# Per-superbatch hand-off of the one-hot tiles from the vector engine to the tensor engine in the edge loop

A Trainium2 kernel in raw Bass, reviewed for correctness before it was run.

## The reference

~~~python
import numpy as np
import jax
import jax.numpy as jnp
def _softmax(x, axis=-1):
    return jax.nn.softmax(x, axis=axis)
def _gelu(x):
    return jax.nn.gelu(x, approximate=True)
def _silu(x):
    return jax.nn.silu(x)
def _sigmoid(x):
    return jax.nn.sigmoid(x)
def _layernorm(x, axis=-1, eps=1e-05):
    m = jnp.mean(x, axis=axis, keepdims=True)
    v = jnp.var(x, axis=axis, keepdims=True)
    return (x - m) / jnp.sqrt(v + eps)
def _scatter_add(tgt, idx, src, axis=0):
    return tgt.at[idx].add(src)
def _segment_sum(src, seg, n):
    return jax.ops.segment_sum(src, seg, n)
kernel_name = 'mk_gnn_resnorm_d2_gnn_r32_619fd0'
def setup_inputs(seed: int=0):
    np.random.seed(seed)
    _w = jnp.asarray
    def _rec_inputs():
        import jax
        import jax.numpy as jnp
        _gk = jax.random.key(seed)
        x = -0.000202 + 1 * jax.random.normal(jax.random.fold_in(_gk, 1), (3125, 128), jnp.float32)
        src = jax.random.randint(jax.random.fold_in(_gk, 2), (100000,), 0, 3125, jnp.int32)
        dst = jax.random.randint(jax.random.fold_in(_gk, 3), (100000,), 0, 3125, jnp.int32)
        _o = jnp.argsort(dst, stable=True)
        src = src[_o]
        dst = dst[_o]
        edge_weight = jax.random.uniform(jax.random.fold_in(_gk, 13), (100000,), jnp.float32, 0.0, 1)
        return (x, src, dst, edge_weight)
    x, src, dst, edge_weight = _rec_inputs()
    def _L0_gnn_setup():
        import jax, jax.numpy as jnp
        import numpy as np
        N_NODES = 50000
        N_EDGES = 25000
        HID = 128
        key = jax.random.key(seed)
        ks = jax.random.split(key, 10)
        s_msg = 1.0 / np.sqrt(2 * HID + 1)
        s_u1 = 1.0 / np.sqrt(2 * HID)
        s_u2 = 1.0 / np.sqrt(HID)
        return {'z': jax.random.normal(ks[0], (N_NODES, HID), dtype=jnp.float32), 'edge_weight': jax.random.uniform(ks[1], (N_EDGES,), dtype=jnp.float32), 'edge_src': jax.random.randint(ks[2], (N_EDGES,), 0, N_NODES), 'edge_dst': jax.random.randint(ks[3], (N_EDGES,), 0, N_NODES), 'Wm': jax.random.normal(ks[4], (2 * HID + 1, HID), dtype=jnp.float32) * s_msg, 'bm': jax.random.normal(ks[5], (HID,), dtype=jnp.float32) * s_msg, 'W1': jax.random.normal(ks[6], (2 * HID, HID), dtype=jnp.float32) * s_u1, 'b1': jax.random.normal(ks[7], (HID,), dtype=jnp.float32) * s_u1, 'W2': jax.random.normal(ks[8], (HID, HID), dtype=jnp.float32) * s_u2, 'b2': jax.random.normal(ks[9], (HID,), dtype=jnp.float32) * s_u2}
    _L0_gnn_all = _L0_gnn_setup()
    _L0_gnn_in = {k: v for k, v in _L0_gnn_all.items() if k in ('Wm', 'bm', 'W1', 'b1', 'W2', 'b2')}
    del _L0_gnn_all
    def _L1_gnn_setup():
        import jax, jax.numpy as jnp
        import numpy as np
        N_NODES = 50000
        N_EDGES = 25000
        IN_CH, HID_CH, OUT_CH = (128, 256, 128)
        def _glorot(key, shape):
            fan_in, fan_out = (shape[1], shape[0])
            lim = float(np.sqrt(6.0 / (fan_in + fan_out)))
            return jax.random.uniform(key, shape, jnp.float32, -lim, lim)
        def _sage_conv(x, src, dst, Wl, bl, Wr, n_nodes):
            msg = x[src]
            agg = jax.ops.segment_sum(msg, dst, num_segments=n_nodes)
            deg = jax.ops.segment_sum(jnp.ones((src.shape[0],), x.dtype), dst, num_segments=n_nodes)
            mean = agg / jnp.maximum(deg, 1.0)[:, None]
            return mean @ Wl.T + bl + x @ Wr.T
        key = jax.random.key(seed)
        ks = jax.random.split(key, 8)
        x = jax.random.normal(ks[0], (N_NODES, IN_CH), jnp.float32)
        edge_index = jax.random.randint(ks[1], (2, N_EDGES), 0, N_NODES, jnp.int64)
        return {'x': x, 'edge_index': edge_index, 'W1l': _glorot(ks[2], (HID_CH, IN_CH)), 'b1l': jnp.zeros((HID_CH,), jnp.float32), 'W1r': _glorot(ks[3], (HID_CH, IN_CH)), 'W2l': _glorot(ks[4], (OUT_CH, HID_CH)), 'b2l': jnp.zeros((OUT_CH,), jnp.float32), 'W2r': _glorot(ks[5], (OUT_CH, HID_CH))}
    _L1_gnn_all = _L1_gnn_setup()
    _L1_gnn_in = {k: v for k, v in _L1_gnn_all.items() if k in ('W1l', 'b1l', 'W1r', 'W2l', 'b2l', 'W2r')}
    del _L1_gnn_all
    return {'x': x, 'src': src, 'dst': dst, 'edge_weight': edge_weight, 'L0_gnn_Wm': _L0_gnn_in['Wm'], 'L0_gnn_bm': _L0_gnn_in['bm'], 'L0_gnn_W1': _L0_gnn_in['W1'], 'L0_gnn_b1': _L0_gnn_in['b1'], 'L0_gnn_W2': _L0_gnn_in['W2'], 'L0_gnn_b2': _L0_gnn_in['b2'], 'L1_gnn_W1l': _L1_gnn_in['W1l'], 'L1_gnn_b1l': _L1_gnn_in['b1l'], 'L1_gnn_W1r': _L1_gnn_in['W1r'], 'L1_gnn_W2l': _L1_gnn_in['W2l'], 'L1_gnn_b2l': _L1_gnn_in['b2l'], 'L1_gnn_W2r': _L1_gnn_in['W2r']}
def reference(x, src, dst, edge_weight, L0_gnn_Wm, L0_gnn_bm, L0_gnn_W1, L0_gnn_b1, L0_gnn_W2, L0_gnn_b2, L1_gnn_W1l, L1_gnn_b1l, L1_gnn_W1r, L1_gnn_W2l, L1_gnn_b2l, L1_gnn_W2r):
    import jax
    import jax.numpy as jnp
    def _L0_gnn_ref(z, edge_weight, edge_src, edge_dst, Wm, bm, W1, b1, W2, b2):
        import jax, jax.numpy as jnp
        import numpy as np
        N_NODES = 50000
        N_EDGES = 25000
        HID = 128
        n, H = z.shape
        Wd, Ws, ww = (Wm[:H], Wm[H:2 * H], Wm[2 * H])
        msgs = z[edge_dst] @ Wd + z[edge_src] @ Ws + edge_weight[:, None] * ww[None, :] + bm
        agg = jax.ops.segment_max(msgs, edge_dst, num_segments=n)
        deg = jax.ops.segment_sum(jnp.ones_like(edge_weight), edge_dst, num_segments=n)
        agg = jnp.where(deg[:, None] > 0, agg, jnp.zeros((), dtype=z.dtype))
        W1a, W1b = (W1[:H], W1[H:])
        hidden = jax.nn.relu(z @ W1a + agg @ W1b + b1)
        return hidden @ W2 + b2
    def _L1_gnn_ref(x, edge_index, W1l, b1l, W1r, W2l, b2l, W2r):
        import jax, jax.numpy as jnp
        import numpy as np
        N_NODES = 50000
        N_EDGES = 25000
        IN_CH, HID_CH, OUT_CH = (128, 256, 128)
        def _glorot(key, shape):
            fan_in, fan_out = (shape[1], shape[0])
            lim = float(np.sqrt(6.0 / (fan_in + fan_out)))
            return jax.random.uniform(key, shape, jnp.float32, -lim, lim)
        def _sage_conv(x, src, dst, Wl, bl, Wr, n_nodes):
            msg = x[src]
            agg = jax.ops.segment_sum(msg, dst, num_segments=n_nodes)
            deg = jax.ops.segment_sum(jnp.ones((src.shape[0],), x.dtype), dst, num_segments=n_nodes)
            mean = agg / jnp.maximum(deg, 1.0)[:, None]
            return mean @ Wl.T + bl + x @ Wr.T
        src, dst = (edge_index[0], edge_index[1])
        n = x.shape[0]
        h = _sage_conv(x, src, dst, W1l, b1l, W1r, n)
        h = jax.nn.relu(h)
        out = _sage_conv(h, src, dst, W2l, b2l, W2r, n)
        return out
    edge_index = jnp.stack([src, dst])
    x = _layernorm(x + _L0_gnn_ref(x, edge_weight, src, dst, L0_gnn_Wm, L0_gnn_bm, L0_gnn_W1, L0_gnn_b1, L0_gnn_W2, L0_gnn_b2), axis=-1)
    x = _layernorm(x + _L1_gnn_ref(x, edge_index, L1_gnn_W1l, L1_gnn_b1l, L1_gnn_W1r, L1_gnn_W2l, L1_gnn_b2l, L1_gnn_W2r), axis=-1)
    return x
_drawn_inputs = setup_inputs
def setup_inputs(seed=0):
    import zlib
    import numpy as np
    out = dict(_drawn_inputs(seed))
    spreads = {'L1_gnn_b1l': (0.0, 0.1), 'L1_gnn_b2l': (0.0, 0.1)}
    factors = {'edge_weight': 8.0}
    for name, (base, spread) in spreads.items():
        noise = np.random.default_rng([zlib.crc32(name.encode()), seed]).standard_normal(out[name].shape)
        drawn = base * np.exp(spread * noise) if base else spread * noise
        out[name] = jnp.asarray(drawn.astype(out[name].dtype))
    for name, factor in factors.items():
        out[name] = (out[name] * factor).astype(out[name].dtype)
    return out
~~~

## The kernel before

This version passed the check below.

Parts that the change does not touch are left out, as marked.

~~~python
import concourse.bass as bass
from concourse import mybir
from contextlib import ExitStack
P = 128
N = 3125
F = 128
HID2 = 256
E = 100000
NT = -(-N // P)
LASTN = N - (NT - 1) * P
SB = 256
NS = -(-E // SB)
LASTE = E - (NS - 1) * SB
NG = -(-NS // 2)
BB = -(-NS // P)
BLAST = NS - (BB - 1) * P
EW = 2 * NG * SB
W = 13
COLS = NT * W
AW = N + W
AWORDS = NT * AW // 2
HR = 4
GR = 4
RAW = 5
MR = 2
WR = 2
RC = 16
XG = 4
NX = -(-NT // XG)
NODST = 4095
BIG = 1.7e38
EPS = 1e-5
SLACK = 32
NBL = -(-N // 512)
LATE = NT - 3
ROWS = 4
LOAD = 8
STEP = -(-P // ROWS)
OWN = tuple(range(STEP + 6, NG - 2, STEP))
MERGED = 22 * P
ORDER = (0, 1, 2, 3, 4, 5, 6)
PAIRS = [(t, min(2, NT - t)) for j in ORDER for t in range(4 * j, min(4 * j + 4, NT), 2)]
PAIR_STARTS = [t for t, m in PAIRS]
SOURCES = [h for t, m in PAIRS for h in range(t, t + m)]
CHUNKS = ((0, 4), (4, 8), (8, 12), (12, 16), (16, 19), (19, 22), (22, NT))
MOST = 18
CR = 8
WIDE = 8
PICKS = ((33, 19), (47, 33), (61, 47), (75, 61), (89, 75), (103, 89), (117, 103), (131, 117), (145, 131))
PICKED = tuple(g for g, _ in PICKS)
SPLITS = ((11, 0, 8), (13, 8, 16), (15, 16, 24), (16, 24, NT))
HOTS = 4
RAWS = 3
ROW = AW // 2
SPARE = 1185
FREE = 2 * SPARE
NODES = "a source node, which is below N"
STARTS = "a superbatch's first destination node, which is below N"
# ... lines 59 to 72 left out
def plan():
    made = []
    for p in range(4):
        s = 32 * p + 38
        for q in range(p):
            made.append((s, p, 4 * q, 4 * q + 4, True))
            s += 2
        s = max(s, 32 * p + 49)
        for j in range(p + 1):
            made.append((s, j, 4 * p, 4 * p + 4, j == 0))
            s += 2
    for j in range(4):
        made.append((162 + j, j, 16, 18, j == 0))
    for q in range(4):
        made.append((166 + 2 * q, 4, 4 * q, 4 * q + 4, True))
    for j in range(4):
        made.append((177 + j, j, 18, 20, j == 0))
    made.append((181, 4, 16, 20, True))
    for n, q in enumerate((4, 0, 1, 2, 3)):
        made.append((183 + n, 5, 4 * q, 4 * q + 4, n > 0))
    for j in range(6):
        made.append((190 + j, j, 20, LATE, j == 0))
    return made
PIECES = plan()
LOADS = [c for c, p in enumerate(PIECES) if p[4]]
DEGREES = [(32 * p + 61 + i, p, 9 * i, min(9 * i + 9, NT)) for p in range(4) for i in range(3)]
DEGREES += [(174, 4, 0, 8), (175, 4, 8, 16), (176, 4, 16, NT), (188, 5, 0, NT), (NG + 3, 6, 0, NT)]
DEGREE_SLOTS = [k for k, _, _, h1 in DEGREES if h1 == NT]
DRAIN = ((NG + 2, 0, 4), (NG + 5, 4, 8), (NG + 6, 8, 12), (NG + 8, 12, 18), (NG + 9, 18, LATE))
def landings(g):
    return sum(0 if i in PICKED else 4 - (i in OWN) for i in range(g % GR, g + 1, GR))
def hots(k):
    return [(i, h) for i, (g, a) in enumerate(PICKS) if a <= k < g
            for h in range(NT * (k - a) // (g - a), NT * (k - a + 1) // (g - a))]
def supers(g):
    return range(2 * g, min(2 * g + 2, NS))
def edges(g):
    return len(supers(g)) * SB
def gnn_kernel(nc, x, src, dst, w, Wm, bm, W1, b1, W2, b2, W1lT, b1l, W1rT, W2lT, b2l, W2rT, out):
    f32, i32, bf16, f16, f32r = mybir.dt.float32, mybir.dt.int32, mybir.dt.bfloat16, mybir.dt.float16, mybir.dt.float32r
    ALU, ACT = mybir.AluOpType, mybir.ActivationFunctionType
    def dram(name, shape, dt=f32):
        return nc.dram_tensor(name, shape, dt, kind="Internal").ap()
# ... lines 116 to 127 left out
    with ctx:
        def sb(name, shape, dt=f32):
            return ctx.enter_context(nc.sbuf_tensor(name, shape, dt))
        def sem(name):
            return ctx.enter_context(nc.semaphore(name))
# ... lines 133 to 194 left out
        AREA = 15776
        area_at = -(-nc.sbuf_base // 32) * 32
        area = sb("area", [P, AREA])
        (aggT, xr0, xTt, _, tmp, hT, pt, zr, xr1, edge,
         src_n, lo_n, key_n, key3_n, key2_n, gring, hot_l, hot_d, hot_x, S, St, mask, sel, i_key, i_hi, i_rel, quad, raw_w) = carve(
            area,
            (f32, AW), (f32, F), (f32, P), (bf16, P), (f32, P), (f32, P), (bf16, 3, F), (f32, 2, P), (f32, P), (bf16, WR, 512),
            (i32, 2, NS), (f32, 2, NS), (f32, 2, NS), (bf16, 2, 2 * NG), (bf16, NS + 1),
            (f32, GR * 4, F),
            (bf16, HR, 2, P), (bf16, HR, 2, COLS), (bf16, HR, NT + 1),
            (f32, 2, 512), (f32, 512), (bf16, MR, 512), (f32, 2, 2, 2, W),
            (f16, COLS + 1), (bf16, NT + 1), (bf16, W + 1), (bf16, 4, 3 * F), (f32, 1024))
        raw_l = raw_w.rearrange("p (a b) -> p a b", b=512)
        far = [aggT[:, FREE + 256 * i:FREE + 256 * i + 256].bitcast(bf16).rearrange("p (a e) -> p a e", e=P) for i in range(RAWS)]
# ... lines 209 to 231 left out
        G_AT = AW + 5 * F + 512 + 2 * HID2
        RING_AT = G_AT + NT * 3 * F // 2
# ... lines 234 to 271 left out
        bank = [ctx.enter_context(nc.psum_tensor(f"bank{i}", [P, 512], f32)) for i in range(8)]
# ... lines 273 to 300 left out
        t_ps, scanned, sT_ps, st_sb = sem("t_ps"), sem("scanned"), sem("sT_ps"), sem("st_sb")
        made, picked, ae_ps, ae_sb = sem("made"), sem("picked"), sem("ae_ps"), sem("ae_sb")
        l_xr, xr_ps, xr_sb = [sem(f"l_xr{i}") for i in range(2)], sem("xr_ps"), sem("xr_sb")
        deg_ps, deg_sb, scale_sb, scale_st = (sem(n) for n in ("deg_ps", "deg_sb", "scale_sb", "scale_st"))
# ... lines 305 to 324 left out
        IN, LANDED = 96, 32
        PE_RUN, ACT_RUN, DVE_RUN = 2 * NS, NS, 3 * NS + 1
        PE_TILE, ACT_TILE, DVE_TILE = (5, 3, 0), (4, 2, 1), (7, 2, 5)
        DVE_COUNT = 3 * NS + 5
# ... lines 329 to 341 left out
        def tiled(table, t, m):
            return table[t * P:(t + m) * P, :].rearrange("(t p) f -> p t f", p=P)
        def slots(k, off):
            return k - off if 0 <= k - off < NG else None
        def tiles(k, off, late=0):
            return [t for t in range(NT) if turn(t) + off + (late if t >= NT - 2 else 0) == k]
        def last_tile(k, off, late):
            return [t for t in range(NT) if turn(t) + off + (late if t == NT - 1 else 0) == k]
        SLOTS = NG + 5 + 17
# ... lines 351 to 362 left out
        LAST = len(CHUNKS)
        @block.sync
        def _(sp):
# ... lines 366 to 424 left out
            def usual():
# ... lines 426 to 479 left out
                for k in range(NG + 5):
# ... lines 481 to 496 left out
                    for n, c in enumerate(LOADS):
                        if PIECES[c][0] - 1 == k:
                            load_quad(n, len([t for t in range(NT) if turn(t) + 12 <= k]))
                sp.wait_ge(made, NS)
                sp.wait_ge(picked, NG)
                sp.wait_ge(t_ps, NG)
                sp.wait_ge(x1_st, 32 * 20)
                for i, (a, b) in enumerate(((0, 8), (8, 16), (16, 20))):
                    sp.dma_start(gparts[:, a:b, :], tiled(parts_d, a, b - a)).then_inc(l_parts[i], 16)
                sp.wait_ge(ae_ps, NS)
                sp.wait_ge(ae_sb, NS)
                sp.wait_ge(x1_st, 32 * (NT - 2))
# ... lines 509 to 666 left out
        def _(act):
# ... lines 668 to 710 left out
            copy_raw(0)
            for n, (u, tile) in enumerate(((0, lo_n), (1, lo_n), (0, key_n), (1, key_n), (0, key3_n), (1, key3_n))):
                if n == 4:
                    copy_raw(1)
                act.wait_ge(nat_T, n + 1)
                nc.scalar.copy(tile[:, u, 0:NS], bank[(6, 7, 0, 1)[n % 4]][:, 0:NS]).then_inc(nat_sb, 1)
            act.wait_ge(nat_T, 7)
            nc.scalar.copy(key2_n[:, 0:NS], bank[0][:, 0:NS]).then_inc(nat_sb, 1)
            copy_raw(2)
            act.wait_ge(wd_T, 1)
# ... lines 721 to 729 left out
            def usual():
                starts = []
                def adjacent(g):
                    for s in supers(g):
                        if s % RC == 0:
                            starts[:] = nc.values_load_multi_w_load_instructions(
                                d0_r[:, s:min(s + RC, NS)], engines=[mybir.EngineType.Activation], min_val=0, max_val=N - 1,
                                skip_runtime_bounds_check_because=STARTS)[1]
                        at = starts[s % RC]
                        act.wait_ge(ae_ps, s + 1)
                        if s:
                            act.wait_ge(ae_sb, s)
                        nc.scalar.copy(adj[:, :, bass.ds(at, W)], A_BANK[s % 2][:, 0:COLS].rearrange("p (h w) -> p h w", w=W))
                        nc.scalar.copy(aggT[:, bass.ds(at, W)], A_BANK[s % 2][:, 384:384 + W]).then_inc(ae_sb, 1)
                def messages(g):
# ... lines 745 to 800 left out
                for k in range(SLOTS):
                    if k == 3:
                        copy_raw(4)
                    if slots(k, 2) is not None:
                        adjacent(k - 2)
                    if slots(k, 1) is not None:
                        messages(k - 1)
                    for n, (at, h0, h1) in enumerate(SPLITS):
# ... lines 809 to 897 left out
        def _(pool):
# ... lines 899 to 905 left out
            def gathers(g):
# ... lines 907 to 912 left out
                elif g >= GR:
                    pool.wait_ge(t_ps, g - GR + 1)
                for s in supers(g):
                    for u in range(1 if g in OWN and s % 2 else 2):
                        pool.indirect_dma_start(gring[:, g % GR * 4 + s % 2 * 2 + u, :], None, x if g < RAW else zs_d[0:N, :],
                                                bass.IndirectOffsetOnAxis(ap=first_n[:, 2 * s + u:2 * s + u + 1] if g < 2 else src_n[:, u, s:s + 1], axis=0)).then_inc(landed[g % GR], 16)
            for g in range(RAW):
# ... lines 920 to 938 left out
            def general():
                pool.wait_ge(q_begin, 16 * 6)
                nc.gpsimd.iota(node_i[:, :], pattern=[[P, NT]], base=0, channel_multiplier=1).then_inc(q_noded, 1)
                def run(q, i, table, loads):
                    pool.wait_ge(q_in[q], i * IN + loads)
                    pool.sem_inc(q_noted, 1)
                    for u in range(2):
                        pool.indirect_dma_start(q_rows[:, u, :], None, table,
                                                bass.IndirectOffsetOnAxis(ap=q_idx[:, u:u + 1], axis=0)).then_inc(q_got[q], 16)
                def runs(q, table):
# ... lines 949 to 953 left out
                def ends(q, free):
                    for t in range(NT):
                        if t:
                            pool.wait_ge(q_dve, free(t))
                        pool.indirect_dma_start(q_e[:, :], None, run_d[0:NS * SB, :],
                                                bass.IndirectOffsetOnAxis(ap=q_end[:, t:t + 1], axis=0)).then_inc(q_ends[q], 16)
                runs(0, zs_d[0:N, :])
# ... lines 961 to 970 left out
        def _(dve):
# ... lines 972 to 987 left out
            dve.wait_ge(consts, 1)
            nc.vector.tensor_copy(i_key[:, 0:COLS], io_i[:, 0:COLS])
            nc.vector.tensor_copy(i_hi[:, 0:NT], io_i[:, 1:NT + 1])
            nc.vector.tensor_copy(i_rel[:, 0:W], io_i[:, 1:W + 1])
            nc.vector.tensor_copy(node_c[:, :], all_i[:, :])
            link(nc.vector.tensor_copy(num_f[:, :], num_i[:, :]))
            link(nc.vector.tensor_scalar(num_f[:, :], num_f[:, :], 8.0, -float(SLACK), ALU.mult, ALU.add))
            dve.wait_ge(l_src, 48)
            link(nc.vector.tensor_scalar(hi_i[:, :, :], src_i[:, :, :], 7, None, ALU.logical_shift_right))
            nc.vector.tensor_copy(hi_f[:, :, :], hi_i[:, :, :])
            dve.wait_ge(dst_f_ready, 1)
# ... lines 999 to 1013 left out
            nc.vector.tensor_reduce(count_e[:, :], ends_f[:, :, :], mybir.AxisListType.X, ALU.add)
            dve.wait_ge(l_ww, 16)
            link(nc.vector.tensor_copy(ww_p[0:1, 0, :], ww_row[0:1, :]))
            link(nc.vector.tensor_tensor(ww_res[0:1, :], ww_row[0:1, :], ww_p[0:1, 0, :], ALU.subtract))
            link(nc.vector.tensor_copy(ww_p[0:1, 1, :], ww_res[0:1, :]))
            nc.vector.tensor_tensor(ww_p[0:1, 2, :], ww_res[0:1, :], ww_p[0:1, 1, :], ALU.subtract).then_inc(ww_ready, 1)
            rows_out(0)
            dve.wait_ge(w_high, 1)
            nc.vector.tensor_tensor(res[:, 0, :], w_s[:, 0, :], wp_s[:, 0, 0, :], ALU.subtract).then_inc(w_rest, 1)
            dve.wait_ge(w_high, 2)
            nc.vector.tensor_tensor(res[:, 1:BB, :], w_s[:, 1:BB, :], wp_s[:, 0, 1:BB, :], ALU.subtract).then_inc(w_rest, 1)
            rows_out(1)
            link(nc.vector.tensor_tensor(rel[:, :, :], dst_f[:, :, :], first.broadcast_to([P, BB, SB]), ALU.subtract))
            rows_out(2)
            dve.wait_ge(w_mid, 1)
            nc.vector.tensor_tensor(wp_s[:, 2, 0, :], res[:, 0, :], wp_s[:, 1, 0, :], ALU.subtract).then_inc(w_ready0, 1)
            dve.wait_ge(src_f_ready, 1)
            nc.vector.scalar_tensor_tensor(lo_f[:, :, :], hi_f[:, :, :], -float(P), src_f[:, :, :], ALU.mult, ALU.add).then_inc(rows_ready[0], 1)
            rows_out(3)
            dve.wait_ge(w_mid, 2)
            nc.vector.tensor_tensor(wp_s[:, 2, 1:BB, :], res[:, 1:BB, :], wp_s[:, 1, 1:BB, :], ALU.subtract).then_inc(w_ready, 1)
            rows_out(4)
            nc.vector.scalar_tensor_tensor(key_f[:, :, :], hi_f[:, :, :], float(W), rel[:, :, :], ALU.mult, ALU.add).then_inc(rows_ready[1], 1)
            rows_out(5)
            nc.vector.scalar_tensor_tensor(key3_f[:, :, :], rel[:, :, :], 1.0, ends_f[:, :, :], ALU.add, ALU.mult).then_inc(rows_ready[2], 1)
            rows_out(6)
            link(nc.vector.tensor_tensor(key2_f[:, :, :], dst_f[:, :, P:SB], after.broadcast_to([P, BB, P]), ALU.is_equal))
            nc.vector.scalar_tensor_tensor(key2_f[:, :, :], hi_f[:, :, P:SB], 1.0, key2_f[:, :, :], ALU.add, ALU.mult).then_inc(rows_ready[3], 1)
            middle = dst_f[:, :, P - 1:P]
            nc.vector.tensor_tensor(bad[:, 0, :].unsqueeze(2), after, first, ALU.subtract)
            nc.vector.tensor_tensor(bad[:, 1, :].unsqueeze(2), middle, first, ALU.is_le)
            nc.vector.tensor_tensor(bad[:, 2, :].unsqueeze(2), middle, after, ALU.is_ge)
            nc.vector.tensor_tensor(bad[:, 3, :].unsqueeze(2), first, num_f[:, :].unsqueeze(2), ALU.is_lt)
            nc.vector.scalar_tensor_tensor(bad[:, 5, :].unsqueeze(2), first, 2.0 * SLACK, num_f[:, :].unsqueeze(2), ALU.subtract, ALU.is_gt)
            link(nc.vector.tensor_scalar(over[0:1, 2:3], dst_f[0:1, 0, 0:1], 0.0, None, ALU.is_gt))
            nc.vector.tensor_tensor(bad[:, 4, :], bad[:, 0, :], count_e[:, :], ALU.is_gt)
            link(nc.vector.tensor_scalar(bad[:, 0, :], bad[:, 0, :], float(W - 1), None, ALU.is_gt))
            nc.vector.tensor_reduce(over[:, 0:1], bad[:, :, 0:BB - 1], mybir.AxisListType.XY, ALU.add)
            link(nc.vector.tensor_reduce(over[0:BLAST, 1:2], bad[0:BLAST, :, BB - 1:BB], mybir.AxisListType.XY, ALU.add))
            link(nc.vector.tensor_reduce(over[:, 3:4], over[:, 0:3], mybir.AxisListType.X, ALU.add))
            nc.vector.tensor_scalar(over[:, 3:4], over[:, 3:4], 1.0, None, ALU.min).then_inc(bad_ready, 1)
            dve.wait_ge(bad_ps, 1)
            nc.vector.tensor_copy(large[0:1, 0:1], bank[4][0:1, 0:1]).then_inc(large_ready, 1)
            dve.wait_ge(wc_ps, 1)
            nc.vector.tensor_tensor(c0_c, bank[5][:, 256:257], b1_c, ALU.add)
            nc.vector.tensor_tensor(wc[:, :], bank[5][:, P:2 * P], w1a[:, :], ALU.add).then_inc(wc_sb, 1)
            dve.wait_ge(nat_sb, 7)
            def usual():
                def one_hots(g):
                    for s in supers(g):
                        if s >= HR:
                            dve.wait_ge(ae_ps, s - HR + 2)
                        r = s % HR
                        for u in range(2):
                            nc.vector.tensor_scalar(hot_l[:, r, u, :], i_key[:, 0:P], lo_n[:, u, s:s + 1], None, ALU.is_equal)
                            nc.vector.tensor_scalar(hot_d[:, r, u, :], i_key[:, 0:COLS], key_n[:, u, s:s + 1], None, ALU.is_equal)
                        nc.vector.tensor_scalar(hot_x[:, r, 0:NT], i_hi[:, 0:NT], key2_n[:, s:s + 1], None, ALU.is_equal).then_inc(made, 1)
                def pick(g):
                    if g >= 2:
                        dve.wait_ge(ae_ps, 2 * (g - 1))
                    lasts = key3_n[:, :, 2 * g:2 * g + 2].unsqueeze(3).broadcast_to([P, 2, 2, W])
                    near = i_rel[:, 0:W].unsqueeze(1).unsqueeze(1).broadcast_to([P, 2, 2, W])
                    nc.vector.tensor_tensor(sel[:, g % 2, :, :, :], near, lasts, ALU.is_equal).then_inc(picked, 1)
                def scan(g):
                    n = edges(g)
                    dve.wait_ge(t_ps, g + 1)
                    dve.wait_ge(l_mask[g % MR], 16 * (g // MR + 1))
                    if g:
                        dve.wait_ge(scanned, g)
                    nc.vector.tensor_tensor_scan(S[:, g % 2, 0:n], mask[:, g % MR, 0:n], (G_BANK if g in PICKED else T_BANK[g % 2])[:, 0:n],
                                                 S[:, (g + 1) % 2, 511:512] if g else 0.0, ALU.min, ALU.max).then_inc(scanned, 1)
                def add_piece(c, j, first):
                    a, b = span(j)
                    acc, made_by = aggT[:, a:b], (bank[0] if j == 6 else L_BANK)
                    dve.wait_ge(piece_ps, c + 1)
                    if c:
                        dve.wait_ge(acc_sb, c)
                    if first:
                        nc.vector.tensor_copy(acc, made_by[:, 0:b - a]).then_inc(acc_sb, 1)
                    else:
                        nc.vector.tensor_tensor(acc, made_by[:, 0:b - a], acc, ALU.add).then_inc(acc_sb, 1)
                def degree_row(j):
                    n, w = strips(j)
                    dve.wait_ge(deg_ps, j + 1)
                    if j in (1, 2, 6):
                        dve.wait_ge(scale_st, 16 * j)
                    nc.vector.tensor_scalar(degree_rows(j)[0:32 * n, 0:w], L_BANK[0:32 * n, 0:w], 1.0, None, ALU.max).then_inc(deg_sb, 1)
                def scale_from(j):
                    n, w = strips(j)
                    dve.wait_ge(deg_sb, j + 1)
                    rows = degree_rows(j)[0:32 * n, 0:w]
                    nc.vector.reciprocal(rows, rows).then_inc(scale_sb, 1)
                def stats(t):
                    k = size(t)
                    y = tmp[0:k, :]
                    dve.wait_ge(o_ps, t + 1)
                    if t:
                        dve.wait_ge(parts_sb, t)
                    nc.vector.tensor_tensor(y, M0[0:k, 2 * P:2 * P + F], x_rows(t)[0:k, :], ALU.add).then_inc(y_sb, 1)
                    dve.wait_ge(y_sb, t + 1)
                    link(nc.vector.tensor_tensor(y, y, b2_c[0:k, :], ALU.add))
                    link(nc.vector.bn_stats(st[0:k, 0, :], y))
                    nc.vector.bn_aggr(mv[0:k, 0, :], st[0:k, 0, :]).then_inc(var_sb, 1)
                def normed(t):
                    k = size(t)
                    dve.wait_ge(sd_sb, t + 1)
                    link(nc.vector.reciprocal(rs[0:k, 0:1], sd[0:k, 0:1]))
                    nc.vector.tensor_scalar(hid(t)[0:k, :], tmp[0:k, :], mv[0:k, 0, 0:1], rs[0:k, 0:1], ALU.subtract, ALU.mult).then_inc(x1_sb, 1)
                def three_parts(t):
                    k = size(t)
                    p, rest = (pt[0:k] if t < NT - 2 else part(t)[0:k, :].rearrange("p (a f) -> p a f", f=F)), tmp[0:k, :]
                    if t >= NT - 2:
                        dve.wait_ge(ae_ps, NS)
                    dve.wait_ge(x1_sb, t + 1)
                    link(nc.vector.tensor_copy(p[:, 0, :], hid(t)[0:k, :]))
                    link(nc.vector.tensor_tensor(rest, hid(t)[0:k, :], p[:, 0, :], ALU.subtract))
                    link(nc.vector.tensor_copy(p[:, 1, :], rest))
                    nc.vector.tensor_tensor(p[:, 2, :], rest, p[:, 1, :], ALU.subtract).then_inc(parts_sb, 1)
                def low_part(n, h0, h1):
                    dve.wait_ge(zs_high_sb, n + 1)
                    k = size(h0)
                    nc.vector.tensor_tensor(zs_low[n][0:k], zs_raw[0:k, h0:h1, :], zs_high[n][0:k].bitcast(f32), ALU.subtract).then_inc(zs_low_sb, 1)
                for k in range(SLOTS):
                    if k < NG:
                        scan(k)
                    for c, s, j, h0, h1, _ in pieces(k, 1) + pieces(k):
                        if (s if j == 5 else s + (h1 - h0) // 2 - 1) == k:
                            add_piece(c, j, j not in [p[1] for p in PIECES[:c]])
                    if slots(k, 1) is not None:
                        pick(k - 1)
                        one_hots(k - 1)
                    for t in tiles(k, 9):
                        three_parts(t)
                    for t in tiles(k, 8):
                        normed(t)
                    for t in tiles(k, 6):
                        stats(t)
                    if k in DEGREE_SLOTS[:6]:
                        degree_row(DEGREE_SLOTS.index(k))
                    if k - 1 in DEGREE_SLOTS[:6]:
                        scale_from(DEGREE_SLOTS.index(k - 1))
                    for n, (at, h0, h1) in enumerate(SPLITS):
                        if at == k:
                            low_part(n, h0, h1)
                    if k == NG + 10:
                        add_piece(len(PIECES), 6, True)
                        degree_row(6)
                        scale_from(6)
                def mean(i):
                    j = ORDER[i]
                    n = width(j)
                    dve.wait_ge(l1_ps, i + 1)
                    dve.wait_ge(l_sc[i % 2], 16 * (i // 2 + 1))
                    dve.wait_ge(acc_sb, len(PIECES) + 1)
                    m = aggT[:, 512 * j:512 * j + n]
                    link(nc.vector.tensor_tensor(m, bank[i % 3][:, 0:n], m, ALU.add))
                    nc.vector.tensor_tensor(m, m, scT[i % 2][:, 0:n], ALU.mult).then_inc(mean_sb, 1)
                def joined(i):
                    n = width(ORDER[i])
                    dve.wait_ge(h1_ps, i + 1)
                    dve.wait_ge(l_zr, 16 * (i + 1))
                    if i >= 2:
                        dve.wait_ge(gr_ps, pairs_of(i - 2)[-1] + 1)
                    dve.wait_ge(zr_ps, NT)
                    for a in range(2):
                        last = nc.vector.tensor_tensor(hB[:, i % 2, a, 0:n], bank[3 + a][:, 0:n], zrT[:, a, 0:n], ALU.add)
                    last.then_inc(h1_pre, 1)
                def split(n):
                    t, m = PAIRS[n]
                    k = size(t)
                    b = bank[5 + n % 3][0:k, 0:m * HID2].rearrange("p (t f) -> p t f", f=HID2)
                    a = x1g(n)[0:k, 0:m, :]
                    dve.wait_ge(l_x1[n % 4], 16 * (n // 4 + 1))
                    dve.wait_ge(g_high, n + 1)
                    high = g_pair(n)[:, :, 0, :].bitcast(f32)
                    nc.vector.tensor_tensor(g_pair(n)[:, :, 1, :], b[:, :, 0:F], high, ALU.subtract).then_inc(g_sb, 1)
                    nc.vector.tensor_tensor(a, b[:, :, F:2 * F], a, ALU.add).then_inc(r_sb, 1)
                def cast(u):
                    j, i = divmod(u, NT)
# ... lines 1193 to 1265 left out
            def general():
# ... lines 1267 to 1271 left out
                def run(q, i):
                    at = dve_at(q) + 1
                    dve.wait_ge(q_pe, i * 2 + (pe_at(q) + 1))
                    dve.wait_ge(q_dve, i * 3 + at)
                    nc.vector.tensor_scalar(q_on[:, :], q_mask[:, :], 0.0, None, ALU.is_gt).then_inc(q_dve, 1)
                    dve.wait_ge(q_dve, i * 3 + (at + 1))
                    m, op0, op1 = (q_mask, ALU.min, ALU.max) if q == 0 else (q_on, ALU.mult, ALU.add)
# ... lines 1279 to 1290 left out
                def count(i, n):
# ... lines 1292 to 1296 left out
                    for a, op in enumerate((ALU.is_le, ALU.is_lt)):
                        for t in range(NT):
                            last = nc.vector.tensor_scalar(q_junk[:, a * NT + t, 0:n], q_dst[:, 0:n], node[:, t:t + 1], None, op, ALU.add,
                                                           accum_out=q_acc[:, a, t:t + 1])
                    last.then_inc(q_dve, 1)
# ... lines 1302 to 1321 left out
                dve.wait_ge(q_dve, at + 1)
                nc.vector.tensor_scalar(q_has[:, :], q_scl[:, :], 1.0, None, ALU.min).then_inc(q_dve, 1)
                dve.wait_ge(q_dve, at + 2)
                nc.vector.tensor_scalar(q_scl[:, :], q_scl[:, :], 1.0, None, ALU.max).then_inc(q_dve, 1)
                dve.wait_ge(q_dve, at + 3)
                nc.vector.reciprocal(q_scl[:, :], q_scl[:, :]).then_inc(q_dve, 1)
                dve.wait_ge(q_dve, at + 4)
                nc.vector.tensor_tensor(q_scl[:, :], q_scl[:, :], q_has[:, :], ALU.mult).then_inc(q_dve, 1)
                for t in range(NT):
# ... lines 1331 to 1335 left out
                    dve.wait_ge(q_dve, at + 1)
                    nc.vector.tensor_scalar(q_a[0:k, :], q_a[0:k, :], q_has[0:k, t:t + 1], None, ALU.mult).then_inc(q_dve, 1)
                    dve.wait_ge(q_pe, pe_now + 5)
                    nc.vector.tensor_tensor(q_y[0:k, :], bank[4][0:k, 0:F], q_x[0:k, :], ALU.add).then_inc(q_dve, 1)
# ... lines 1340 to 1343 left out
                for t in range(NT):
                    k, at, pe_now = size(t), dve_at(2) - NT * 2 + 2 * t, pe_at(1) + PE_RUN + 3 * t
                    dve.wait_ge(q_ends[1], 16 * t + 16)
                    dve.wait_ge(q_tile[1], 48 * t + 16)
                    nc.vector.tensor_scalar(q_a[0:k, :], q_e[0:k, :], q_scl[0:k, t:t + 1], None, ALU.mult).then_inc(q_dve, 1)
                    dve.wait_ge(q_pe, pe_now + 3)
                    nc.vector.tensor_copy(q_o[0:k, :], bank[4][0:k, 0:F])
# ... lines 1351 to 1361 left out
        def _(pe):
# ... lines 1363 to 1417 left out
                else:
                    pe.wait_ge(landed[g % GR], 16 * (landings(g) - 4 + n // P))
                    for b in range(n // P):
                        rows = gring[:, g % GR * 4 + b, :]
                        if g in OWN and b == 3:
                            i = OWN.index(g)
                            pe.wait_ge(l_own[i % 2], 16 * P * (i // 2 + 1))
                            rows = own[:, i % 2, :]
                        last = nc.tensor.matmul(o[:, b * P:(b + 1) * P], rows, ident[:, :],
                                                start=False, stop=b == n // P - 1, is_transpose=True)
                last.then_inc(t_ps, 1)
            raw_T(0)
            pe.wait_ge(rows_ready[0], 1)
            natural(0, lo_f, 0)
            natural(1, lo_f, 1)
            pe.wait_ge(rows_ready[1], 1)
            natural(2, key_f, 0)
            natural(3, key_f, 1)
            raw_T(1)
            pe.wait_ge(rows_ready[2], 1)
            natural(4, key3_f, 0)
            natural(5, key3_f, 1)
            pe.wait_ge(rows_ready[3], 1)
            natural(6, key2_f, 0)
            raw_T(2)
            pe.wait_ge(zs_sb, NX)
            pe.wait_ge(bad_ready, 1)
            nc.tensor.matmul(bank[4][0:1, 0:1], over[:, 3:4], over[:, 4:5], start=True, stop=True).then_inc(bad_ps, 1)
            pe.wait_ge(l_par, 16 * 10)
            nc.tensor.transpose(bank[5][:, 0:P], wd[:, :], ident[:, :]).then_inc(wd_T, 1)
            pe.wait_ge(wd_sb, 1)
            nc.tensor.matmul(bank[5][:, P:2 * P], wdT[:, :], w1b[:, :], start=True, stop=True)
            nc.tensor.matmul(bank[5][:, 2 * P:2 * P + 1], w1b[:, :], bm_c, start=True, stop=True).then_inc(wc_ps, 1)
            pe.wait_ge(nat_sb, 7)
            pe.wait_ge(wc_sb, 1)
            pe.wait_ge(large_ready, 1)
            pe.wait_ge(l_ww, 64)
            rows_T(0)
            rows_T(1)
            raw_T(3)
            def usual():
                def products(g):
                    n = edges(g)
                    pe.wait_ge(scanned, g + 1)
                    for b in range(n // P):
                        last = nc.tensor.transpose(S_BANK[:, b * P:(b + 1) * P], S[:, g % 2, b * P:(b + 1) * P], ident[:, :])
                    last.then_inc(sT_ps, 1)
                def adjacent(g):
                    pe.wait_ge(made, supers(g)[-1] + 1)
                    for s in supers(g):
                        o, r, q = A_BANK[s % 2], s % HR, (s - 1) % HR
                        if s >= 2:
                            pe.wait_ge(ae_sb, s - 1)
                        for u in range(2):
                            last = nc.tensor.matmul(o[:, 0:COLS], hot_l[:, r, u, :], hot_d[:, r, u, :], start=u == 0,
                                                    stop=u == 1 and s == 0)
                        if s:
                            last = nc.tensor.matmul(o[:, 0:COLS].rearrange("p (h w) -> p h w", w=W)[:, :, 0], hot_l[:, q, 1, :],
                                                    hot_x[:, q, 0:NT], start=False, stop=True)
                    pe.wait_ge(st_sb, g + 1)
                    for s in supers(g):
                        o = A_BANK[s % 2]
                        for u in range(2):
                            b = s % 2 * 2 + u
                            last = nc.tensor.matmul(o[:, 384:384 + WIDE * W].rearrange("p (n w) -> p n w", w=W), St[:, b * P:(b + 1) * P],
                                                    sel[:, g % 2, u, s % 2, :].unsqueeze(1).broadcast_to([P, WIDE, W]),
                                                    start=u == 0, stop=u == 1)
                        last.then_inc(ae_ps, 1)
                def x_turned(t):
                    k = size(t)
                    pe.wait_ge(l_xr[t % 2], 16 * (t // 2 + 1))
                    if t:
                        pe.wait_ge(xr_sb, t)
                        pe.wait_ge(y_sb, min(t, NT - 2))
                    if t == NT - 2:
                        pe.wait_ge(scanned, PICKED[-1] + 1)
                    nc.tensor.transpose(x_bank(t)[:, 0:k], x_rows(t)[0:k, :], ident[0:k, 0:k]).then_inc(xr_ps, 1)
                def degree(j, h0, h1):
                    a, b = span(j)
                    if h0 == 0:
                        pe.wait_ge(ae_sb, NS if j == 6 else supers(last_group(b // P - 1))[-1] + 1)
                        pe.wait_ge(acc_sb, len([p for p in PIECES if p[0] < DEGREE_SLOTS[j]]))
                    n, w = strips(j)
                    for h in range(h0, h1):
                        for q in range(n):
                            last = nc.tensor.matmul(L_BANK[32 * q:32 * q + 32, 0:w], ones_b[:, 0:32], adj[:, h, a + w * q:a + w * q + w],
                                                    start=h == 0, stop=h == NT - 1, tile_position=(0, 32 * q))
                    if h1 == NT:
                        last.then_inc(deg_ps, 1)
                def values(t):
                    k = size(t)
                    pe.wait_ge(xr_sb, t + 1)
                    pe.wait_ge(ae_sb, supers(last_group(t))[-1] + 1)
                    if t:
                        pe.wait_ge(y_sb, t)
                        pe.wait_ge(x1T_sb, t - 1 if t == NT - 1 else t)
                    nc.tensor.matmul(M0[:, 0:k], wc[:, :], xTt[:, 0:k], start=True, stop=False)
                    nc.tensor.matmul(M0[:, 0:k], w1b[:, :], aggT[:, t * P:t * P + k], start=False, stop=True).then_inc(v_ps, 1)
                def outputs(t):
                    k = size(t)
# ... lines 1518 to 1544 left out
                def half_piece(c, j, h0, h1, at):
                    n = len([i for i in LOADS if i <= c]) - 1
                    if at == h0:
                        pe.wait_ge(l_quad[n % 2], 16 * (n // 2 + 1))
                        pe.wait_ge(ae_sb, supers(last_group(span(j)[1] // P - 1))[-1] + 1)
                        if c:
                            pe.wait_ge(acc_sb, c)
# ... lines 1552 to 1558 left out
                def pick_rows(i, h):
# ... lines 1560 to 1566 left out
                    for part_of in (zs_high[at], zs_low[at]):
                        last = nc.tensor.matmul(G_BANK.rearrange("p (a e) -> p a e", e=P), part_of[0:n, h - SPLITS[at][1], :], hot_r[u % HOTS][0:n],
                                                start=h == 0 and part_of is zs_high[at], stop=False)
                    last.then_inc(hot_used, 1)
                def drain_piece(h0, h1):
# ... lines 1572 to 1585 left out
                for k in range(SLOTS):
# ... lines 1587 to 1595 left out
                    if 2 <= k < NG:
                        rows_T(k)
                    if slots(k, 2) is not None:
                        adjacent(k - 2)
                    if slots(k, 1) is not None:
                        products(k - 1)
                    for t in tiles(k, 11):
# ... lines 1603 to 1687 left out
            def general():
# ... lines 1689 to 1722 left out
                for t in range(NT):
# ... lines 1724 to 1734 left out
                    for o, wt in ((bank[4][0:k, 0:F], q_w2l), (bank[4][0:k, F:2 * F], q_w2r)):
                        for a in range(2):
                            last = nc.tensor.matmul(o, q_h[:, a, 0:k], wt[:, a, :], start=a == 0, stop=a == 1 and wt is q_w2l)
                    last = nc.tensor.matmul(bank[4][0:k, F:2 * F], q_one[0:1, 0:k], q_b2l[0:1, :], start=False, stop=True)
                    last.then_inc(q_pe, 1)
                runs(2)
            by_shape(pe, usual, general)
_INS = ["x", "src", "dst", "edge_weight", "L0_gnn_Wm", "L0_gnn_bm", "L0_gnn_W1", "L0_gnn_b1", "L0_gnn_W2", "L0_gnn_b2",
        "L1_gnn_W1l", "L1_gnn_b1l", "L1_gnn_W1r", "L1_gnn_W2l", "L1_gnn_b2l", "L1_gnn_W2r"]
_TRANSPOSED = ["L1_gnn_W1l", "L1_gnn_W1r", "L1_gnn_W2l", "L1_gnn_W2r"]
def kernel(**inputs):
# ... lines 1746 to 1751 left out
    for name in _INS:
# ... lines 1753 to 1755 left out
        args.append(nc.dram_tensor(f"in_{name}_dram", a.shape, _mybir.dt.from_np(a.dtype), kind="ExternalInput").ap())
    args.append(nc.dram_tensor("out_0_dram", (N, F), _mybir.dt.float32, kind="ExternalOutput").ap())
# ... lines 1758 to 1761 left out
~~~

## The change

The one-hot matrices for a group's two superbatches were built back to back after the scan, and the tensor engine waited for both. This version builds them one superbatch at a time. The first goes ahead of the slot's scan, while the scan's input is still being transposed, and the second stays after the pick. The tensor engine now waits on `made` per superbatch, so its adjacency matmuls can start on the first superbatch before the second is ready.

~~~diff
--- before.py
+++ after.py
@@ -1058,17 +1058,16 @@
             nc.vector.tensor_tensor(c0_c, bank[5][:, 256:257], b1_c, ALU.add)
             nc.vector.tensor_tensor(wc[:, :], bank[5][:, P:2 * P], w1a[:, :], ALU.add).then_inc(wc_sb, 1)
             dve.wait_ge(nat_sb, 7)
             def usual():
-                def one_hots(g):
-                    for s in supers(g):
-                        if s >= HR:
-                            dve.wait_ge(ae_ps, s - HR + 2)
-                        r = s % HR
-                        for u in range(2):
-                            nc.vector.tensor_scalar(hot_l[:, r, u, :], i_key[:, 0:P], lo_n[:, u, s:s + 1], None, ALU.is_equal)
-                            nc.vector.tensor_scalar(hot_d[:, r, u, :], i_key[:, 0:COLS], key_n[:, u, s:s + 1], None, ALU.is_equal)
-                        nc.vector.tensor_scalar(hot_x[:, r, 0:NT], i_hi[:, 0:NT], key2_n[:, s:s + 1], None, ALU.is_equal).then_inc(made, 1)
+                def one_hots(s):
+                    if s >= HR:
+                        dve.wait_ge(ae_ps, s - HR + 2)
+                    r = s % HR
+                    for u in range(2):
+                        nc.vector.tensor_scalar(hot_l[:, r, u, :], i_key[:, 0:P], lo_n[:, u, s:s + 1], None, ALU.is_equal)
+                        nc.vector.tensor_scalar(hot_d[:, r, u, :], i_key[:, 0:COLS], key_n[:, u, s:s + 1], None, ALU.is_equal)
+                    nc.vector.tensor_scalar(hot_x[:, r, 0:NT], i_hi[:, 0:NT], key2_n[:, s:s + 1], None, ALU.is_equal).then_inc(made, 1)
                 def pick(g):
                     if g >= 2:
                         dve.wait_ge(ae_ps, 2 * (g - 1))
                     lasts = key3_n[:, :, 2 * g:2 * g + 2].unsqueeze(3).broadcast_to([P, 2, 2, W])
@@ -1133,16 +1132,20 @@
                     dve.wait_ge(zs_high_sb, n + 1)
                     k = size(h0)
                     nc.vector.tensor_tensor(zs_low[n][0:k], zs_raw[0:k, h0:h1, :], zs_high[n][0:k].bitcast(f32), ALU.subtract).then_inc(zs_low_sb, 1)
                 for k in range(SLOTS):
+                    hot = supers(k - 1) if slots(k, 1) is not None else ()
+                    for s in hot[:1]:
+                        one_hots(s)
                     if k < NG:
                         scan(k)
                     for c, s, j, h0, h1, _ in pieces(k, 1) + pieces(k):
                         if (s if j == 5 else s + (h1 - h0) // 2 - 1) == k:
                             add_piece(c, j, j not in [p[1] for p in PIECES[:c]])
                     if slots(k, 1) is not None:
                         pick(k - 1)
-                        one_hots(k - 1)
+                    for s in hot[1:]:
+                        one_hots(s)
                     for t in tiles(k, 9):
                         three_parts(t)
                     for t in tiles(k, 8):
                         normed(t)
@@ -1462,11 +1465,11 @@
                     for b in range(n // P):
                         last = nc.tensor.transpose(S_BANK[:, b * P:(b + 1) * P], S[:, g % 2, b * P:(b + 1) * P], ident[:, :])
                     last.then_inc(sT_ps, 1)
                 def adjacent(g):
-                    pe.wait_ge(made, supers(g)[-1] + 1)
                     for s in supers(g):
                         o, r, q = A_BANK[s % 2], s % HR, (s - 1) % HR
+                        pe.wait_ge(made, s + 1)
                         if s >= 2:
                             pe.wait_ge(ae_sb, s - 1)
                         for u in range(2):
                             last = nc.tensor.matmul(o[:, 0:COLS], hot_l[:, r, u, :], hot_d[:, r, u, :], start=u == 0,
~~~

## The check

The check is the build for the chip, then a run in the instruction-level simulator with its race detector on. The run must end, and the outputs must be finite and agree with the reference within bounds. The ways it can end:

A. it passes
B. a data race: two accesses to the same memory (SBUF, PSUM or DRAM) that nothing orders, a PSUM bank conflict among them
C. a semaphore race: a wait that different increments can meet, or an increment or clear that is not ordered with a wait and can change what the wait sees
D. deadlock or hang: instructions wait on each other for ever, whether the build finds the cycle, the simulator stops, or the run times out
E. NaN or inf turns up in an output or on the way
F. wrong values: finite, but they differ from the reference by more than the check allows
G. a read of memory that was never written or still holds another tile's data, or an access out of bounds
H. the build refuses the kernel: no space, an operand or instruction that the hardware rules do not allow, or a check of the builder such as low-precision accumulation
I. the chip stops the program with an error

## The review, before the run

**Sizes.** E = 100000 and SB = 256 give NS = 391 and NG = 196. Group g holds supers 2g and 2g+1, except g = 195, where `range(2 * g, min(2 * g + 2, NS))` is only {390}.

**Slots of hot_l, hot_d, hot_x (HR = 4).** DVE writes slot s%4 after `dve.wait_ge(ae_ps, s - HR + 2)`, so supers up to s-3 are finished. That covers super s-4, and also super s-3, which reads slot q = (s-1)%HR through `hot_l[:, q, 1, :]` and `hot_x`. The condition is unchanged and correct.

**Counts of made.** DVE still raises it once per super, in order 0..390, for a total of 391. PE waits s+1 per super, and SP's `sp.wait_ge(made, NS)` still matches. There is one producer, so no increments are ambiguous.

**Deadlock.** In slot k the first one_hots(2k-2) now precedes scan(k) and needs ae_ps ≥ 2k-4, which is adjacent(k-3) in PE slot k-1. That needs:
- made from DVE slot k-2;
- st_sb ≥ k-2, from scan(k-3);
- ACT copies of group k-4.

The visible PE piece waits in slot k-1 use acc_sb from DVE slot k-2 or earlier. None of this needs scan(k) or the add_piece of slot k. At startup, slot 3 waits for ae_ps ≥ 2, which PE slot 2 supplies from made = 2 of DVE slot 1. No cycle appears.

**T_BANK reuse.** products(k-2) waits for scanned ≥ k-1 in PE slot k-1, before rows_T(k). It does not lean on made.

**sel, written by pick(g) on DVE and read by the second loop of adjacent(g) on PE.** `picked` is incremented here, but the only visible wait on it is SP's `sp.wait_ge(picked, NG)`. PE's adjacent has no wait on it. In the old code the order came through `made`: pick(k-1) was issued before one_hots(k-1), so `made` ≥ last super + 1 implied that pick was done.

For a two-super group this survives. hot[1:] follows pick, and PE has waited for made ≥ 2g+2 before it reads sel.

For g = 195, hot is (390,), so hot[:1] takes super 390 and hot[1:] is empty. In DVE slot 196 the order is one_hots(390) with made → 391, and only then pick(195), which writes sel[:, 1]. PE's adjacent(195) in slot 197 waits for made ≥ 391, which no longer covers that write.

**Other possible edges to pick(195).**
- `pe.wait_ge(st_sb, g + 1)` leads back through ACT and products(195) to scanned = 196. That is scan(195) in DVE slot 195, before pick(195).
- ae_sb comes from ACT copies of earlier supers.
- A later DVE increment could cover it by program order, but slots 196 to 198 appear to hold none. The load of quads at `turn(t) + 12 <= k`, together with the ±32 slack, suggests that turn(22) is about 185 and turn(23) about 193. Then stats(22), normed(22) and three_parts(22) fall at about 191, 193 and 194, and stats(23) at about 199.
- Degree rows 0 to 5 end by slot 189. The last listed piece is added at 195, and piece 6 at NG+10.

So PE's read of sel[:, 1] for super 390 is unordered against the DVE write. In simulated time pick probably finishes first, because nothing heavy sits between it and one_hots(390). The values would then be right, but a race detector that follows semaphore order should report the pair.

**The other direction on sel.** pick(195) overwrites what adjacent(193) read, guarded by `ae_ps` ≥ 388. That is safe.

**Shapes and numerics.** Slicing a range or an empty tuple is valid. The arithmetic and the accumulation flags are unchanged.

The least trusted place is the single-super last group: one_hots(390) before pick(195). The remaining doubt is a wait on `picked` in the unseen PE lines.

Chances: A 9, B 83, C 2, D 2, E 1, F 1, G 1, H 1, I 0.

Forecast: B

## The result

The version failed with a data race.

~~~text
RaceCondition: Single-core race (core 0)
READ(area) without proper synchronization with prior op WRITE(area) which is DVE instruction #2695, but this READ is only synchronized with DVE instructions through #2694.
Prior Instruction I-23319 : DVE TensorTensor wait:S[ae_ps]>=388 out=[dt.float32@area_set+13748:[[15776, 128], [1, 52]]] in=[dt.bfloat16@area_set+27952:[[31552, 128], [0, 2], [0, 2], [1, 13]], dt.bfloat16@area_set+14686:[[31552, 128], [392, 2], [1, 2], [0, 13]]] op=AluOpType.is_equal  update:S[picked]++1
Current Instruction I-32371 :  PE Matmult wait:S[st_sb]>=196 out=[dt.float32@bank4_set+384:[[512, 128], [1, 104]]] in=[dt.float32@area_set+13748:[[15776, 128], [0, 8], [1, 13]], dt.float32@area_set+12672:[[15776, 128], [1, 128]]] start_tensor_calc=True stop_tensor_calc=False tile_size=(128, 128) tile_position=(0, 0) 
~~~

## The repair

A later version passed the same check. Against the failing version:

~~~diff
--- before.py
+++ after.py
@@ -1471,18 +1471,19 @@
                         pe.wait_ge(made, s + 1)
                         if s >= 2:
                             pe.wait_ge(ae_sb, s - 1)
                         for u in range(2):
                             last = nc.tensor.matmul(o[:, 0:COLS], hot_l[:, r, u, :], hot_d[:, r, u, :], start=u == 0,
                                                     stop=u == 1 and s == 0)
                         if s:
                             last = nc.tensor.matmul(o[:, 0:COLS].rearrange("p (h w) -> p h w", w=W)[:, :, 0], hot_l[:, q, 1, :],
                                                     hot_x[:, q, 0:NT], start=False, stop=True)
+                    pe.wait_ge(picked, g + 1)
                     pe.wait_ge(st_sb, g + 1)
                     for s in supers(g):
                         o = A_BANK[s % 2]
                         for u in range(2):
                             b = s % 2 * 2 + u
                             last = nc.tensor.matmul(o[:, 384:384 + WIDE * W].rearrange("p (n w) -> p n w", w=W), St[:, b * P:(b + 1) * P],
                                                     sel[:, g % 2, u, s % 2, :].unsqueeze(1).broadcast_to([P, WIDE, W]),
                                                     start=u == 0, stop=u == 1)
                         last.then_inc(ae_ps, 1)
~~~

## Why

The fault lies in the new order of the DVE slot loop, and it shows only in the last group. NS is 391 and NG is 196. `supers(g)` returns two superbatches for every group except g = 195, where it returns only {390}.

The tensor engine reads `sel[:, g % 2, u, s % 2, :]` in the second loop of `adjacent(g)`. The failing version has no wait on `picked` there. The read was ordered after `pick(g)` only indirectly, through `made`. In the earlier version `pick(k - 1)` was issued before `one_hots(k - 1)`, so every `made` increment of a group implied that the group's pick had finished.

The change breaks that implication for the first superbatch of each group, because `hot[:1]` now runs before `pick`.

- **Group 194.** It has supers 388 and 389. `one_hots(388)` raises `made` to 389, then `pick(194)` runs, then `one_hots(389)` raises `made` to 390. The PE waits for 389 and 390 before it reads `sel`, so the read is still covered.
- **Group 195.** It has only super 390, so `hot[1:]` is empty. In DVE slot 196, `one_hots(390)` raises `made` to 391. `k < NG` is false, so no scan follows. Then `pick(195)` writes `sel` slot 1 and raises `picked` to 196. The PE waits for `made` ≥ 391, which is reached before that write.

The message fits these numbers:

- The prior write waits for `ae_ps` ≥ 388, which is 2 × (195 − 1).
- It writes 52 floats at element 13748, which is one `sel` slot (2 × 2 × 13).
- The current matmul waits for `st_sb` ≥ 196 and reads 13 floats at the same offset, so it is the u = 0 matmul of super 390.
- Its ordering reaches DVE #2694, and the pick is #2695. By code order #2694 is the `hot_x` write of super 390, the one that brought `made` to 391.

The wait on `st_sb` does not help. By the order of the chain it leads back through `products(195)` to `scan(195)`, which runs in DVE slot 195. The activation lines that raise `st_sb` are left out, but the message confirms that nothing beyond #2694 is covered.

The repair is the one line `pe.wait_ge(picked, g + 1)`, placed before the first read of `sel`. In the lines shown `picked` has a single producer, which increments it once per group in order, so `picked` ≥ g + 1 means exactly that `pick(g)` is complete. For g = 195 the PE waits for 196, which only `pick(195)` supplies.

This is a cure and not a silenced check: it adds the missing completion order. For the other 195 groups it is already implied. It makes no cycle: the PE already waits for `one_hots(390)`, directly ahead of `pick(195)`, and the pick's own wait is for `ae_ps` ≥ 388, raised by `adjacent(193)`.

Two parts of the change have nothing to do with the race. Giving `one_hots` a superbatch argument is one. Moving the `made` wait into the loop is the other: for g = 195 the old position also asks for 391, so restoring it alone would leave the race (not run).

The runs do not settle whether the simulated values were right at that moment, nor whether the split saves any time.

## On a chip

Yes, it could do harm: the page "Trainium Architecture — The Big Picture" states that engines run independently and that unsynchronised access to the same memory is a real hazard. If the PE reached the read before the pick had landed, it would use selectors left in slot 1 by group 193 and give wrong aggregate columns for the last superbatch, with no error. That result rests on the code; no chip run is shown, and the pick's place directly behind `one_hots(390)` may often let it win.

## The review in hindsight

The review was right. The deciding step was to ask which semaphore ordered `sel` and find that PE had no wait on `picked`, so the order came only through `made`. It then put the short last group through the slices: "For g = 195, hot is (390,), so hot[:1] takes super 390 and hot[1:] is empty." With the sentences that follow it, that named the same write, read and group as the tool message.

One step was weaker than it looked. The claim that no later DVE increment covers the pick in slots 196 to 198 leaned on "turn(22) is about 185", guessed from a slot rule and `SLACK`, while the definition of `turn` is left out above. The guess was marked as uncertain, and the message's "only synchronized with DVE instructions through #2694" is what closes it.

## What to carry to other kernels

When a producer's instructions are reordered, list every buffer whose reader relies on a semaphore that a neighbouring instruction increments. Such an order holds only while the increment stays behind the write in program order.

Work any split such as `[:1]` and `[1:]` through the last, shorter group, where one half may be empty. Where a buffer has its own semaphore, wait on it at the reader, so that the order no longer depends on the issue order of other work.
